# Context products of the upper head groups: triangular diagonal blocks split into 64-row halves

A Trainium2 kernel in raw Bass, reviewed for correctness before it was run.

## The reference

~~~python
import numpy as np
import jax
import jax.numpy as jnp
def _softmax(x, axis=-1):
    return jax.nn.softmax(x, axis=axis)
def _gelu(x):
    return jax.nn.gelu(x, approximate=True)
def _silu(x):
    return jax.nn.silu(x)
def _sigmoid(x):
    return jax.nn.sigmoid(x)
def _layernorm(x, axis=-1, eps=1e-05):
    m = jnp.mean(x, axis=axis, keepdims=True)
    v = jnp.var(x, axis=axis, keepdims=True)
    return (x - m) / jnp.sqrt(v + eps)
def _scatter_add(tgt, idx, src, axis=0):
    return tgt.at[idx].add(src)
def _segment_sum(src, seg, n):
    return jax.ops.segment_sum(src, seg, n)
kernel_name = 'mk_prb_d1_jaxref_r8_0b5f7f'
def setup_inputs(seed: int=0):
    np.random.seed(seed)
    _w = jnp.asarray
    def _L0_attn_setup():
        import jax, jax.numpy as jnp
        import numpy as np
        EMBED = 128
        HEADS = 16
        HD = EMBED // HEADS
        M = 32
        R = 2
        EPS = 1e-06
        C_CONST = 2.0 + EPS
        CHUNK = 64
        def _features(x, omega, quad_nodes, quad_weights):
            B, H, T, D = x.shape
            xn = x / jnp.maximum(jnp.linalg.norm(x, axis=-1, keepdims=True), 1e-12)
            proj = jnp.einsum('bhtd,rhdm->rbhtm', xn, omega)
            s = quad_nodes[:, None, None, None, None]
            sqrt_2s = jnp.sqrt(2.0 * jnp.maximum(s, 0.0))
            arg = jnp.clip(proj * sqrt_2s - s, -20.0, 20.0)
            feat = jnp.exp(arg) / np.sqrt(M).astype(np.float32)
            feat = feat * jnp.sqrt(jnp.maximum(quad_weights, 0.0))[:, None, None, None, None]
            return jnp.transpose(feat, (1, 2, 3, 0, 4)).reshape(B, H, T, R * M)
        key = jax.random.key(seed)
        ks = jax.random.split(key, 4)
        B, T = (2, 256)
        x = jax.random.normal(ks[0], (B, T, EMBED), jnp.float32)
        Wqkv = jax.random.normal(ks[1], (EMBED, 3 * EMBED), jnp.float32) * 0.02
        bqkv = jnp.zeros((3 * EMBED,), jnp.float32)
        Wout = jax.random.normal(ks[2], (EMBED, EMBED), jnp.float32) * 0.02
        bout = jnp.zeros((EMBED,), jnp.float32)
        omega = jax.random.normal(ks[3], (R, HEADS, HD, M), jnp.float32)
        nodes, weights = np.polynomial.laguerre.laggauss(R)
        quad_nodes = jnp.asarray(nodes / C_CONST, jnp.float32)
        quad_weights = jnp.asarray(weights * (C_CONST / 4.0), jnp.float32)
        return {'x': x, 'Wqkv': Wqkv, 'bqkv': bqkv, 'Wout': Wout, 'bout': bout, 'omega': omega, 'quad_nodes': quad_nodes, 'quad_weights': quad_weights}
    _L0_attn_in = _L0_attn_setup()
    def _L0_ffn_setup():
        import jax, jax.numpy as jnp
        import numpy as np
        EPS = 1e-12
        def rms_norm(t, gamma):
            n = jnp.maximum(jnp.linalg.norm(t, axis=-1, keepdims=True), EPS)
            scale = jnp.sqrt(jnp.asarray(t.shape[-1], t.dtype))
            return t / n * scale * gamma
        key = jax.random.key(seed)
        ks = jax.random.split(key, 4)
        b, s, d = (4, 512, 128)
        e, t = (8, 64)
        hidden = 4 * d
        return {'x': jax.random.normal(ks[0], (b, s, d), dtype=jnp.float32), 'gamma_x': jnp.ones((d,), dtype=jnp.float32), 'gamma_slot': jnp.ones((d,), dtype=jnp.float32), 'slot_embeds': jax.random.normal(ks[1], (e, t, d), dtype=jnp.float32), 'w1': jax.random.normal(ks[2], (d, hidden), dtype=jnp.float32) * (1.0 / np.sqrt(d)), 'w2': jax.random.normal(ks[3], (hidden, d), dtype=jnp.float32) * (1.0 / np.sqrt(hidden))}
    _L0_ffn_in = _L0_ffn_setup()
    _d = {'L0_attn_x': _L0_attn_in['x'], 'L0_attn_Wqkv': _L0_attn_in['Wqkv'], 'L0_attn_bqkv': _L0_attn_in['bqkv'], 'L0_attn_Wout': _L0_attn_in['Wout'], 'L0_attn_bout': _L0_attn_in['bout'], 'L0_attn_omega': _L0_attn_in['omega'], 'L0_attn_quad_nodes': _L0_attn_in['quad_nodes'], 'L0_attn_quad_weights': _L0_attn_in['quad_weights'], 'L0_ffn_gamma_x': _L0_ffn_in['gamma_x'], 'L0_ffn_gamma_slot': _L0_ffn_in['gamma_slot'], 'L0_ffn_slot_embeds': _L0_ffn_in['slot_embeds'], 'L0_ffn_w1': _L0_ffn_in['w1'], 'L0_ffn_w2': _L0_ffn_in['w2']}
    _x0 = _d['L0_attn_x']
    _d['L0_attn_x'] = jax.random.normal(jax.random.fold_in(jax.random.key(seed), 1), (16, 256, 128), dtype=_x0.dtype)
    del _x0
    return _d
def reference(L0_attn_x, L0_attn_Wqkv, L0_attn_bqkv, L0_attn_Wout, L0_attn_bout, L0_attn_omega, L0_attn_quad_nodes, L0_attn_quad_weights, L0_ffn_gamma_x, L0_ffn_gamma_slot, L0_ffn_slot_embeds, L0_ffn_w1, L0_ffn_w2):
    def _L0_attn_ref(x, Wqkv, bqkv, Wout, bout, omega, quad_nodes, quad_weights):
        import jax, jax.numpy as jnp
        import numpy as np
        EMBED = 128
        HEADS = 16
        HD = EMBED // HEADS
        M = 32
        R = 2
        EPS = 1e-06
        C_CONST = 2.0 + EPS
        CHUNK = 64
        def _features(x, omega, quad_nodes, quad_weights):
            B, H, T, D = x.shape
            xn = x / jnp.maximum(jnp.linalg.norm(x, axis=-1, keepdims=True), 1e-12)
            proj = jnp.einsum('bhtd,rhdm->rbhtm', xn, omega)
            s = quad_nodes[:, None, None, None, None]
            sqrt_2s = jnp.sqrt(2.0 * jnp.maximum(s, 0.0))
            arg = jnp.clip(proj * sqrt_2s - s, -20.0, 20.0)
            feat = jnp.exp(arg) / np.sqrt(M).astype(np.float32)
            feat = feat * jnp.sqrt(jnp.maximum(quad_weights, 0.0))[:, None, None, None, None]
            return jnp.transpose(feat, (1, 2, 3, 0, 4)).reshape(B, H, T, R * M)
        B, T, C = x.shape
        qkv = x @ Wqkv + bqkv
        q, k, v = jnp.split(qkv, 3, axis=-1)
        resh = lambda t: t.reshape(B, T, HEADS, HD).transpose(0, 2, 1, 3)
        q, k, v = (resh(q), resh(k), resh(v))
        qf = _features(q, omega, quad_nodes, quad_weights)
        kf = _features(k, omega, quad_nodes, quad_weights)
        Fd = R * M
        nc = T // CHUNK
        to_chunks = lambda t, last: t.reshape(B, HEADS, nc, CHUNK, last).transpose(2, 0, 1, 3, 4)
        qc = to_chunks(qf, Fd)
        kc = to_chunks(kf, Fd)
        vc = to_chunks(v, HD)
        def step(carry, inp):
            kv_state, k_state = carry
            q_ch, k_ch, v_ch = inp
            kv_prod = jnp.einsum('bhtf,bhtd->bhtfd', k_ch, v_ch)
            kv_cur = jnp.cumsum(kv_prod, axis=2) + kv_state[:, :, None]
            k_cur = jnp.cumsum(k_ch, axis=2) + k_state[:, :, None]
            ctx = jnp.einsum('bhtf,bhtfd->bhtd', q_ch, kv_cur)
            den = jnp.maximum(jnp.einsum('bhtf,bhtf->bht', q_ch, k_cur), 1e-06)
            out_ch = ctx / den[..., None]
            return ((kv_cur[:, :, -1], k_cur[:, :, -1]), out_ch)
        init = (jnp.zeros((B, HEADS, Fd, HD), jnp.float32), jnp.zeros((B, HEADS, Fd), jnp.float32))
        _, outs = jax.lax.scan(step, init, (qc, kc, vc))
        out = outs.transpose(1, 2, 0, 3, 4).reshape(B, HEADS, T, HD)
        out = out.transpose(0, 2, 1, 3).reshape(B, T, C)
        return out @ Wout + bout
    def _L0_ffn_ref(x, gamma_x, gamma_slot, slot_embeds, w1, w2):
        import jax, jax.numpy as jnp
        import numpy as np
        EPS = 1e-12
        def rms_norm(t, gamma):
            n = jnp.maximum(jnp.linalg.norm(t, axis=-1, keepdims=True), EPS)
            scale = jnp.sqrt(jnp.asarray(t.shape[-1], t.dtype))
            return t / n * scale * gamma
        b, s, d = x.shape
        e, t, _ = slot_embeds.shape
        xn = rms_norm(x, gamma_x)
        se = rms_norm(slot_embeds, gamma_slot)
        logits = jnp.einsum('bsd,etd->bset', xn, se)
        dispatch = jax.nn.softmax(logits, axis=1)
        slots = jnp.einsum('bsd,bset->betd', xn, dispatch)
        h = jax.nn.gelu(slots @ w1, approximate=False)
        processed = h @ w2
        combine = jax.nn.softmax(logits.reshape(b, s, e * t), axis=-1)
        out = jnp.einsum('bnd,bsn->bsd', processed.reshape(b, e * t, d), combine)
        return out
    x = L0_attn_x
    xn = _layernorm(x, axis=-1)
    x = x + _L0_attn_ref(xn, L0_attn_Wqkv, L0_attn_bqkv, L0_attn_Wout, L0_attn_bout, L0_attn_omega, L0_attn_quad_nodes, L0_attn_quad_weights) + _L0_ffn_ref(xn, L0_ffn_gamma_x, L0_ffn_gamma_slot, L0_ffn_slot_embeds, L0_ffn_w1, L0_ffn_w2)
    return x
_drawn_inputs = setup_inputs
def setup_inputs(seed=0):
    import zlib
    import numpy as np
    out = dict(_drawn_inputs(seed))
    spreads = {'L0_attn_bqkv': (0.0, 0.371),
     'L0_attn_bout': (0.0, 0.1),
     'L0_ffn_gamma_x': (1.0, 0.2),
     'L0_ffn_gamma_slot': (1.0, 0.2)}
    factors = {'L0_attn_Wqkv': 7.457,
     'L0_attn_omega': 8.0,
     'L0_attn_quad_nodes': 8.0,
     'L0_attn_quad_weights': 8.0}
    for name, (base, spread) in spreads.items():
        noise = np.random.default_rng([zlib.crc32(name.encode()), seed]).standard_normal(out[name].shape)
        drawn = base * np.exp(spread * noise) if base else spread * noise
        out[name] = jnp.asarray(drawn.astype(out[name].dtype))
    for name, factor in factors.items():
        out[name] = (out[name] * factor).astype(out[name].dtype)
    return out
~~~

## The kernel before

This version passed the check below.

Parts that the change does not touch are left out, as marked.

~~~python
from contextlib import ExitStack
import concourse.bass as bass
from concourse import mybir
F32 = mybir.dt.float32
F32R = mybir.dt.float32r
F16 = mybir.dt.float16
BF16 = mybir.dt.bfloat16
ALU = mybir.AluOpType
ACT = mybir.ActivationFunctionType
AX_X = mybir.AxisListType.X
B, T, C = 16, 256, 128
HEADS, HD = 16, 8
R, M = 2, 32
GROUPS = HEADS // 4
QUADS = 4
TILES = T // 128
SLOTS = 512
NCH = SLOTS // 128
HID = 512
MCH = HID // 128
LN_EPS = 1e-5
NORM_FLOOR = 1e-24
VAR_FLOOR = NORM_FLOOR * LN_EPS / C
DEN_FLOOR = 1e-6
CLIP = 20.0
LOWEST = -3.0e38
KEYS = 32
BLOCKS = (tuple((k, k, k, T, k) for k in range(0, 128, KEYS))
          + tuple((128 + k, k, 128, 128 + k + KEYS, 256) for k in range(0, 128, KEYS)))
LN_EXP = "natural_log_exp_and_others"
GELU = "gelu_and_others"
SQRT = "sqrt_and_others"
# ... lines 33 to 40 left out
def after(eng, sem, value):
    if isinstance(value, int) and value <= 0:
        return
    eng.wait_ge(sem, value)
def hold(eng, sem, value):
    if isinstance(value, int) and value <= 0:
        return
    eng.wait_ge(sem, value)
    eng.nop(nofuse=True)
def v_col(a):
    return (HD + 1) * (a % 2)
def step(b, k):
    i, u = b
    u += k
    return (i + u // 2, u % 2)
def is_row(b, r):
    i, u = b
    return isinstance(i, int) and 2 * i + u == r
def run_rows(eng, row):
    for u in range(2):
        row((0, u), u == 0, True, True)
    with eng.Fori(1, B // 2 - 1) as i:
        for u in range(2):
            row((i, u), False, True, True)
    for u in range(2):
        row((B // 2 - 1, u), False, u == 0, False)
def build(nc, x, Wqkv, bqkv, Wout, bout, omega, nodes, weights, gamma_x, gamma_slot, slot_embeds,
          w1, w2, out):
    with ExitStack() as ctx:
        def sb(name, shape, dt=F32):
            return ctx.enter_context(nc.sbuf_tensor(name, shape, dt))
        def pb(name, shape):
            return ctx.enter_context(nc.psum_tensor(name, shape, F32))
        def sem(name):
            return ctx.enter_context(nc.semaphore(name))
# ... lines 76 to 123 left out
        stack_t = sb("stack_t", [128, 2, TILES, 2, GROUPS, 128], F16)
        vw = sb("vw", [128, 2, TILES, HEADS, 32])
        feat = sb("feat", [128, 4, 2 * T])
        arg = sb("arg", [128, 4, 2 * T])
        s_sb = sb("s_sb", [128, 8, 2, 384])
        ctx_sb = sb("ctx_sb", [128, 2, T])
        den = sb("den", [128, TILES, HEADS])
# ... lines 131 to 219 left out
        mb_ok = sem("mb_ok")
        cx_ok = sem("cx_ok")
        cs_ok = sem("cs_ok")
        ct_ok = sem("ct_ok")
# ... lines 224 to 251 left out
        VE, VL, VY, VT, SG, NQ, NM, NL, NY, NT, CS, CT_ = range(12)
        def stacked(a):
            return stack[:, :, :, :, :, a, :].rearrange("p j k g u d -> p (j k g u) d")
        def parted():
            return qk_n[:, :, :].rearrange("p j (h d) -> p (j h) d", d=16)
        def home(b, g):
            if is_row(b, B - 1):
                return (x01, p_s)[g][:, :, 384:512]
            if g == 1 and is_row(b, B - 2):
                return x23[:, 1, 0:256].rearrange("p (j t) -> p j t", j=TILES)
            if g == 1:
                return x01[:, 1, 0:256].rearrange("p (j t) -> p j t", j=TILES)
            return p_s[:, :, 384:512]
        def heads_out(b):
            return p_t if is_row(b, B - 1) else x23
        def quarter(rows, q):
            v = rows.rearrange("(a p) c -> p a c", p=32)
            return v[:, q:8 - q:7 - 2 * q, :]
        def omega_part(t, r):
# ... lines 271 to 295 left out
        def _(sp):
# ... lines 297 to 316 left out
            def place(b, k):
# ... lines 318 to 320 left out
                return sp.snap(i * (2 * T) + (u + k) * T)
            def spread(dst, src, n):
                return sp.dma_start(dst[:, :], src.rearrange("(a n) -> a n", a=1).broadcast_to([dst.shape[0], n]))
            for q in range(2):
                sp.dma_start(xin[32 * q:32 * q + 32, 0, :, :], quarter(x[0:T, :], q)).then_inc(d_x[0], 16)
            for h in range(2):
                sp.dma_start(se_rows[:, 2 * h:2 * h + 2, :], slot_embeds[256 * h:256 * h + 256, :].rearrange(
                    "(c p) d -> p c d", p=128)).then_inc(d_se[h], 16)
            for dst, src in ((gx_col, gamma_x), (gs_col, gamma_slot)):
                sp.dma_start(dst[:, :], src.rearrange("(a n) -> a n", n=1)).then_inc(d_gs, 16)
            sp.wait_ge(om_zero, 1)
            load_omega(sp)
# ... lines 333 to 347 left out
            def row(b, first, nxt, nxt2):
                if nxt2:
                    load_x(step(b, 2), place(b, 2))
                if not first:
                    turn_stack(b)
                if not first and not is_row(b, 1):
                    store(step(b, -2), place(b, -2))
            run_rows(sp, row)
# ... lines 356 to 362 left out
        LATE = 2
        @block.gpsimd
        def _(pool):
            pool.memset(ident[:, :], 1.0).then_inc(pool_id, 1)
            pool.wait_ge(pool_id, 1)
            pool.affine_select(out=ident[:, :], in_=ident[:, :], compare_op=ALU.is_equal, fill=0.0, base=0,
                               pattern=[[-1, 128]], channel_multiplier=1).then_inc(pool_id, 1)
            for dst, src, got in ((weight_c, weights, d_wt), (node_c, nodes, d_col)):
                for h in range(2):
                    pool.dma_start(dst[64 * h:64 * h + 64, :],
                                   src.rearrange("(r m n) -> r m n", m=1, n=1).broadcast_to([R, M, 1])
                                   ).then_inc(got, 16)
# ... lines 375 to 392 left out
            for a in range(4):
                one = v_col(a) + HD
                last = pool.memset(vw[:, :, :, QUADS * a:QUADS * a + QUADS, one:one + 1], 1.0)
            last.then_inc(vz_const, 1)
            pool.wait_ge(vz_const, 2)
# ... lines 398 to 403 left out
            def place_v(b):
                hold(pool, qkvs_ok, count(b, 1, 1))
                hold(pool, cx_ok, count(b, 4, -4))
                for a in range(4):
                    heads = slice(QUADS * a, QUADS * a + QUADS)
                    c = 256 + 32 * a
                    last = pool.tensor_copy(vw[:, b[1], :, heads, v_col(a):v_col(a) + HD],
                                            qkv[:, :, c:c + 32].rearrange("p j (h d) -> p j h d", d=HD))
                last.then_inc(v_ok, 1)
            def mask_pair(b, p):
                hold(pool, ev_ok, count(b, 2, p - 5))
                v = s_sb[:, p, :, :].rearrange("p k (a t) -> p k a t", t=128)[:, :, 0:3:2, :]
                m = causal[:, :].rearrange("p (k a t) -> p k a t", k=1, t=128)[:, :, 0:3:2, :].broadcast_to(
                    [128, 2, 2, 128])
                pool.tensor_tensor(v, v, m, ALU.mult).then_inc(mb_ok, 1)
            def mask_b(b, p):
                hold(pool, eb_ok, count(b, 6, p + 1))
                v = s_sb[:, p, 1, :].rearrange("p (a t) -> p a t", t=128)[:, 0:3:2, :]
                m = causal[:, :].rearrange("p (a t) -> p a t", t=128)[:, 0:3:2, :]
                pool.tensor_tensor(v, v, m, ALU.mult).then_inc(mb_ok, 1)
# ... lines 424 to 469 left out
            pool.wait_ge(te_ok, 1)
            v = s_sb[:, 6, 1, :].rearrange("p (a t) -> p a t", t=128)[:, 0:3:2, :]
            m = causal[:, :].rearrange("p (a t) -> p a t", t=128)[:, 0:3:2, :]
            pool.tensor_tensor(v, v, m, ALU.mult).then_inc(mb_ok, 1)
        @block.scalar
        def _(act):
# ... lines 476 to 482 left out
            def xt_high(b):
                after(act, tr_ok, count(b, 1, 1))
                src = x23 if is_row(b, 1) else x01
                nc.scalar.activation(xt_hi[:, b[1], :], src[:, 0, 0:T], ACT.Copy).then_inc(xth_ok, 1)
            def qk_root(b):
# ... lines 488 to 499 left out
            def evac_b(b, p):
                after(act, sb_ok, count(b, 8, p + 1))
                after(act, cx_ok, count(b, 4, p // 2 - 3))
                nc.scalar.activation(s_sb[:, p, 1, :], (p_s, p_t)[p % 2][:, 1, 0:384], ACT.Copy).then_inc(eb_ok, 1)
            def evac_pair(b, p):
                after(act, sa_ok, count(b, 8, p + 1))
                after(act, sb_ok, count(b, 8, p + 1))
                after(act, cx_ok, count(b, 4, p // 2 - 3))
                nc.scalar.activation(s_sb[:, p, :, :], (p_s, p_t)[p % 2][:, :, 0:384], ACT.Copy).then_inc(ev_ok, 1)
            def ctx_copy(b, g):
                after(act, cx_ok, count(b, 4, 2 * g + 2))
                after(act, ct_ok, count(b, 1, 0))
                nc.scalar.activation(ctx_sb[:, g, :].rearrange("p (j t) -> p j t", j=TILES), home(b, g),
                                     ACT.Copy).then_inc(cs_ok, 1)
            def attn_copy(b):
# ... lines 515 to 531 left out
            def proc_copy(b, h):
                after(act, pr_ok, count(b, 2, h + 1))
                nc.scalar.activation(proc[:, 2 * h:2 * h + 2, 0:C],
                                     x01[:, h, 0:256].rearrange("p (c d) -> p c d", d=C), ACT.Copy).then_inc(prs_ok, 1)
            def spread(dst, src, n):
                return act.dma_start(dst[:, :], src.rearrange("(a n) -> a n", a=1).broadcast_to([dst.shape[0], n]))
            for q in range(2, 4):
                act.dma_start(xin[32 * q:32 * q + 32, 0, :, :], quarter(x[0:T, :], q)).then_inc(d_x[0], 16)
# ... lines 540 to 612 left out
            def row(b, first, nxt, nxt2):
# ... lines 614 to 623 left out
                if nxt2:
                    ln_root(b2)
                if not nxt:
                    ctx_copy(bp, 1)
                slots_high(b)
# ... lines 629 to 650 left out
                feature_exp(b, 3)
                if not nxt:
                    proc_copy(b, 0)
                    proc_copy(b, 1)
# ... lines 655 to 657 left out
                evac_b(b, 5)
                if not nxt:
                    attn_copy(bp)
            run_rows(act, row)
            last_row = (B // 2 - 1, 1)
            act.wait_ge(sb_ok, 8 * B - 1)
            nc.scalar.activation(s_sb[:, 6, 1, :], p_s[:, 1, 0:384], ACT.Copy).then_inc(te_ok, 1)
            ctx_copy(last_row, 0)
            ctx_copy(last_row, 1)
# ... lines 667 to 672 left out
        def _(dve):
# ... lines 674 to 708 left out
            def xt_low(b):
                after(dve, xth_ok, count(b, 1, 1))
                src = x23 if is_row(b, 1) else x01
                nc.vector.tensor_tensor(xt_lo[:, b[1], :], src[:, 0, 0:T], xt_hi[:, b[1], :].bitcast(F32),
                                        ALU.subtract).then_inc(xtl_ok, 1)
# ... lines 714 to 740 left out
            def evac_a(b, p):
                after(dve, sa_ok, count(b, 8, p + 1))
                after(dve, cx_ok, count(b, 4, p // 2 - 3))
                nc.vector.tensor_tensor(s_sb[:, p, 0, :], (p_s, p_t)[p % 2][:, 0, 0:384], causal[:, :],
                                        ALU.mult).then_inc(ea_ok, 1)
            def ctx_norm(b):
                after(dve, ct_ok, count(b, 1, 1))
                t = heads_out(b)[:, 0, :].rearrange("p (g j q r) -> p g j q r", g=2, j=TILES, q=QUADS)
                for j in range(TILES):
                    last = nc.vector.tensor_scalar(
                        den[:, j, :].rearrange("p (g k q) -> p g q k", g=2, q=QUADS),
                        t[:, :, j, :, HD:HD + 10:9], DEN_FLOOR, None, ALU.max)
                last.then_inc(dn_ok, 1)
# ... lines 754 to 757 left out
                for a in range(4):
                    rows = t[:, a // 2, :, :, v_col(a):v_col(a) + HD]
                    rn = rden[:, :, QUADS * a:QUADS * a + QUADS].rearrange("p j (q d) -> p j q d", d=1).broadcast_to(
                        [128, TILES, QUADS, HD])
                    last = nc.vector.tensor_tensor(
                        attn[:, :, 32 * a:32 * a + 32].rearrange("p j (q d) -> p j q d", d=HD), rows, rn, ALU.mult)
                last.then_inc(at_ok, 1)
            def token_maximum(b, j):
# ... lines 766 to 803 left out
            b0, b1 = (0, 0), (0, 1)
            nc.vector.memset(s_sb[:, 0, 0, :], 0.0).then_inc(s_zero, 1)
            nc.vector.memset(omega_f[:, :, :], 0.0).then_inc(om_zero, 1)
            nc.vector.memset(vw[:, :, :, :, :], 0.0).then_inc(vz_const, 1)
            ln_stats(b0)
            ln_newton(b0)
# ... lines 810 to 832 left out
                                    ALU.mult).then_inc(se_ok, 1)
            dve.wait_ge(d_gs, 32)
            nc.vector.scalar_tensor_tensor(g_col[:, :], gs_col[:, :], float(C) ** 0.5, gx_col[:, :], ALU.mult,
                                           ALU.mult).then_inc(gs_s, 1)
            dve.wait_ge(d_rows, 16)
            qkv_bias(b0)
            squares(dve, b0)
            qk_norms(b0)
            dve.wait_ge(f_root, 1)
            nc.vector.tensor_scalar(coef_pos[:, :], coef[:, :], 1e-30, None, ALU.max).then_inc(f_pos, 1)
            dve.wait_ge(se_h, 1)
            nc.vector.scalar_tensor_tensor(se_lo[:, :], x01[:, 1, :], g_col[:, 0:1], se_hi[:, :].bitcast(F32),
                                           ALU.mult, ALU.subtract).then_inc(se_l, 1)
            qk_newton(b0)
            qk_apply(dve, b0)
            def first_row():
                b, b2 = b0, step(b0, 2)
                token_maximum(b, 0)
                stack_low(dve, b0)
                token_maximum(b, 1)
                slot_maxima(b)
                ln_stats(b1)
                dve.wait_ge(d_col, 32)
                nc.vector.tensor_scalar(f_low[:, :], node_c[:, :], -CLIP, None, ALU.add)
                nc.vector.tensor_scalar(f_high[:, :], node_c[:, :], CLIP, None, ALU.add)
                dve.wait_ge(f_ln, 1)
                nc.vector.tensor_tensor(f_bias[:, :], coef_ln[:, :], node_c[:, :], ALU.subtract).then_inc(f_ok, 1)
                ln_newton(b1)
                ln_scale(b1)
                slots_norm(b, 0)
                xt_low(b1)
                slots_norm(b, 1)
                clip(b, 0)
                slots_low(b)
                clip(b, 1)
                qkv_bias(b1)
                evac_a(b, 0)
                evac_a(b, 1)
                qk_norms(b1)
                ln_stats(b2)
                evac_a(b, 2)
                evac_a(b, 3)
                clip(b, 2)
                ln_newton(b2)
                ln_scale(b2)
                qk_newton(b1)
                clip(b, 3)
                xt_low(b2)
                add_experts(b)
                evac_a(b, 4)
                evac_a(b, 5)
            def row(b, first, nxt, nxt2):
                if first:
                    first_row()
                    return
                b1, b2, bp = step(b, 1), step(b, 2), step(b, -1)
                for j in range(TILES):
                    token_maximum(b, j)
                slot_maxima(b)
                if nxt2:
                    ln_stats(b2)
                clip(b, 0)
                slots_norm(b, 0)
                slots_norm(b, 1)
                clip(b, 1)
                if nxt:
                    qkv_bias(b1)
                evac_a(b, 0)
                evac_a(b, 1)
                slots_low(b)
                if nxt:
                    qk_norms(b1)
                evac_a(b, 2)
                evac_a(b, 3)
                if nxt:
                    qk_newton(b1)
                if nxt2:
                    ln_newton(b2)
                if nxt2:
                    ln_scale(b2)
                clip(b, 2)
                if nxt:
                    ctx_norm(bp)
                clip(b, 3)
                if nxt:
                    add_experts(b)
                else:
                    ctx_norm(bp)
                if nxt2:
                    xt_low(b2)
                if nxt:
                    add_attention(bp)
                evac_a(b, 4)
                evac_a(b, 5)
            run_rows(dve, row)
            last_row = (B // 2 - 1, 1)
            for p, u, done in ((6, 0, sa_ok), (7, 0, sa_ok), (7, 1, sb_ok)):
                dve.wait_ge(done, 8 * (B - 1) + p + 1)
                nc.vector.tensor_tensor(s_sb[:, p, u, :], (p_s, p_t)[p % 2][:, u, 0:384], causal[:, :],
                                        ALU.mult).then_inc(tl_ok, 1)
            add_attention((B // 2 - 1, 0))
            ctx_norm(last_row)
            add_experts(last_row)
            add_attention(last_row)
        @block.tensor
        def _(pe):
            def three(dst, a_hi, a_lo, w_hi, w_lo, start, stop):
                for i, (a, w) in enumerate(((a_hi, w_hi), (a_hi, w_lo), (a_lo, w_hi))):
                    mm = nc.tensor.matmul(dst, a, w, start=start and i == 0, stop=stop and i == 2,
                                          skip_group_check=True)
                return mm
            def transposes(b):
                after(pe, xg_ok, count(b, 1, 1))
                after(pe, prs_ok, count(b, 2, -3))
                if is_row(b, 1):
                    pe.wait_ge(ec_ok, 1)
                dst = x23 if is_row(b, 1) else x01
                for j in range(TILES):
                    mm = nc.tensor.transpose(dst[:, 0, 128 * j:128 * j + 128], xg[:, b[1], j, 0:C], ident[:, :])
                mm.then_inc(tr_ok, 1)
            def qkv_product(b):
                after(pe, xtl_ok, count(b, 1, 1))
                after(pe, xth_ok, count(b, 1, 1))
                after(pe, ec_ok, count(b, 1, 0))
                for j in range(TILES):
                    sl = slice(128 * j, 128 * j + 128)
                    three(x23[:, j, 0:384], xt_hi[:, b[1], sl], xt_lo[:, b[1], sl], wqkv_hi[:, :], wqkv_lo[:, :],
                          True, True).then_inc(qkv_ok, 1)
            def project(b, g):
                after(pe, d_st, count(b, 16, 16))
                if g == 0:
                    hold(pe, ev_ok, count(b, 2, -1))
                    hold(pe, cs_ok, count(b, 2, -1))
                elif g == 1:
                    hold(pe, ev_ok, count(b, 2, 0))
                else:
                    hold(pe, ea_ok, count(b, 6, g + 1))
                    hold(pe, eb_ok, count(b, 6, g + 1))
                for u, done in enumerate((ft_ok, fg_ok)):
                    rows = slice(64 * u, 64 * u + 64)
                    nc.tensor.matmul((p_s, p_t)[g % 2][:, u, :], omega_st[rows, g, :],
                                     stack_t[rows, b[1], :, :, g, :].rearrange("p j k t -> p k j t"), start=True,
                                     stop=True).then_inc(done, 1)
            def scores(b, p):
                after(pe, fe_ok, count(b, 4, p // 2 + 1))
                if p in (0, 1, 4, 5):
                    hold(pe, cl_ok, count(b, 4, (1, 2, 0, 0, 3, 4)[p]))
                else:
                    hold(pe, ea_ok, count(b, 6, p - 1))
                    hold(pe, eb_ok, count(b, 6, p - 1))
                dst = (p_s, p_t)[p % 2]
                for keys, rows, lo, hi, o in BLOCKS:
                    for u, done in enumerate((sa_ok, sb_ok)):
                        f = feat[64 * u:64 * u + 64, p % 4, :]
                        mm = nc.tensor.matmul(dst[rows:rows + KEYS, u, o:o + hi - lo], f[:, T + keys:T + keys + KEYS],
                                              f[:, lo:hi], start=True, stop=True, skip_group_check=True)
                        if keys == T - KEYS:
                            mm.then_inc(done, 1)
            def context(b, a):
                dst = home(b, a // 2)
                one_bank = a // 2 == 1 and not is_row(b, B - 1)
                for kt, j in ((0, 0), (0, 1), (1, 1)):
                    for q in range(QUADS):
                        p = 2 * a + q // 2
                        o = 128 * (kt + j)
                        mm = nc.tensor.matmul(dst[32 * q:32 * q + 32, j, :], vw[:, b[1], kt, QUADS * a + q, :],
                                              s_sb[:, p, q % 2, o:o + 128],
                                              start=(kt == 0 and a % 2 == 0 and not (one_bank and j == 1)),
                                              stop=(kt == j and a % 2 == 1), skip_group_check=True)
                mm.then_inc(cx_ok, 1)
            def lump_low(b, last):
                after(pe, v_ok, count(b, 1, 1))
                after(pe, ea_ok, count(b, 6, 4))
                after(pe, mb_ok, count(b, 8, 4))
                if last:
                    pe.wait_ge(prs_ok, 2 * B)
                else:
                    after(pe, ev_ok, count(b, 2, 1))
                context(b, 0)
                context(b, 1)
            def lump_high(b, last):
                after(pe, ea_ok, count(b, 6, 6))
                if last:
                    pe.wait_ge(tl_ok, 3)
                    pe.wait_ge(mb_ok, 8 * B - 1)
                else:
                    after(pe, mb_ok, count(b, 8, 8))
                    if is_row(b, B - 2):
                        pe.wait_ge(ec_ok, B)
                    else:
                        after(pe, slv_ok, count(b, 2, 4))
                context(b, 2)
                context(b, 3)
            def ctx_transposed(b):
                after(pe, cs_ok, count(b, 2, 2))
                if is_row(b, B - 1):
                    pe.wait_ge(tl_ok, 3)
                else:
                    after(pe, ge_ok, count(b, 2, 4))
                for g in range(2):
                    for j in range(TILES):
                        o = 256 * g + 128 * j
                        mm = nc.tensor.transpose(heads_out(b)[:, 0, o:o + 128], ctx_sb[:, g, 128 * j:128 * j + 128], ident[:, :])
                mm.then_inc(ct_ok, 1)
            def attn_back(b):
                after(pe, at_ok, count(b, 1, 1))
                for j in range(TILES):
                    mm = nc.tensor.transpose(heads_out(b)[:, 1, 128 * j:128 * j + 128], attn[:, j, :], ident[:, :])
                mm.then_inc(ab_ok, 1)
            def attention_out(b):
                after(pe, as_ok, count(b, 1, 1))
                for j in range(TILES):
                    mm = nc.tensor.matmul(heads_out(b)[:, 1, 256 + 128 * j:384 + 128 * j], attn_t[:, 128 * j:128 * j + 128],
                                          wout_sb[:, :], start=True, stop=True, skip_group_check=True)
                mm.then_inc(wo_ok, 1)
            def logits_tokens(b, nxt):
                if nxt and not is_row(b, 0):
                    after(pe, xth_ok, count(b, 1, 2))
                    after(pe, xtl_ok, count(b, 1, 2))
                else:
                    after(pe, xth_ok, count(b, 1, 1))
                    after(pe, xtl_ok, count(b, 1, 1))
                after(pe, prs_ok, count(b, 2, 0))
                hi, lo = xt_hi[:, b[1], :], xt_lo[:, b[1], :]
                for j in range(TILES):
                    sl = slice(128 * j, 128 * j + 128)
                    three(x01[:, j, :], hi[:, sl], lo[:, sl], se_hi[:, :], se_lo[:, :], True, False).then_inc(lg_ok, 1)
            def logits_turned(b):
                after(pe, lc_ok, count(b, 2, 2))
                for c in range(NCH):
                    if c % 2 == 0:
                        after(pe, (o1_ok, o2_ok)[c // 2], count(b, 1, -(c // 2)))
                    for j in range(TILES):
                        o = T * (c % 2) + 128 * j
                        mm = nc.tensor.matmul(x23[:, c // 2, o:o + 128], log_sb[:, j, 128 * c:128 * c + 128],
                                              ident[:, :], start=(j == 0 and c % 2 == 0), stop=False,
                                              is_transpose=True, skip_group_check=True)
                    if c % 2 == 1:
                        mm.then_inc(lt_ok, 1)
            def shift(b):
                after(pe, mx_ok, count(b, 2, 2))
                for j in range(TILES):
                    for c in range(NCH):
                        mm = nc.tensor.matmul(x01[:, j, 128 * c:128 * c + 128],
                                              maxima[:, c:c + 1].broadcast_to([128, 128]), neg_ident[:, :],
                                              start=False, stop=True, skip_group_check=True)
                    mm.then_inc(shd_ok, 1)
                ni = neg_ident[:, :].rearrange("p (a t) -> p a t", a=1).broadcast_to([128, 2, 128])
                for h in range(2):
                    for j in range(TILES):
                        v = x23[:, h, :].rearrange("p (c t) -> p c t", c=2)[:, :, 128 * j:128 * j + 128]
                        mm = nc.tensor.matmul(v, maxima[:, 4 + j:5 + j].broadcast_to([128, 128]), ni,
                                              start=False, stop=True, skip_group_check=True)
                mm.then_inc(shc_ok, 1)
            def slot_sums(b, half):
                after(pe, ed_ok, count(b, 2, 2))
                for c in (2 * half, 2 * half + 1):
                    for j in range(TILES):
                        mm = nc.tensor.matmul(x01[:, half, 129 * (c % 2):129 * (c % 2) + 129],
                                              disp[:, j, 128 * c:128 * c + 128], xg[:, b[1], j, :],
                                              start=(j == 0), stop=(j == TILES - 1), skip_group_check=True)
                mm.then_inc(sl_ok, 1)
            def slots_transposed(b):
                after(pe, slv_ok, count(b, 2, 2))
                for c in range(NCH):
                    mm = nc.tensor.transpose(x01[:, 0, 128 * c:128 * c + 128], slot_v[:, c, :], ident[:, :])
                mm.then_inc(slt_ok, 1)
            def hidden(b, first, nxt, half):
                if half == 0:
                    after(pe, sll_ok, count(b, 1, 1))
                    after(pe, slh_ok, count(b, 1, 1))
                elif nxt:
                    after(pe, qkvs_ok, count(b, 1, 2))
                else:
                    after(pe, ec_ok, count(b, 1, 1))
                    after(pe, cs_ok, count(b, 2, 0))
                for m in (2 * half, 2 * half + 1):
                    if m == 1 and not first:
                        after(pe, cs_ok, count(b, 2, 0))
                    sl = slice(128 * m, 128 * m + 128)
                    mm = three((x01, x23)[half][:, m % 2, :], w1_hi[:, sl], w1_lo[:, sl], slot_hi[:, :],
                               slot_lo[:, :], True, True)
                mm.then_inc(hd_ok, 1)
            def processed_low(b, parts):
                after(pe, ge_ok, count(b, 2, 1))
                for m in parts:
                    for c in range(NCH):
                        o = 128 * (c % 2)
                        nc.tensor.matmul(x01[:, c // 2, o:o + 128], hid_t[:, m, 128 * c:128 * c + 128],
                                         w2_sb[:, m, :], start=(m == 0 and c % 2 == 0), stop=False,
                                         skip_group_check=True)
            def processed_high(b):
                after(pe, ge_ok, count(b, 2, 2))
                for c in range(NCH):
                    o = 128 * (c % 2)
                    for m in (2, 3):
                        mm = nc.tensor.matmul(x01[:, c // 2, o:o + 128], hid_t[:, m, 128 * c:128 * c + 128],
                                              w2_sb[:, m, :], start=False, stop=(m == 3), skip_group_check=True)
                    if c % 2 == 1:
                        mm.then_inc(pr_ok, 1)
            def combine(b, chunks):
                after(pe, ec_ok, count(b, 1, 1))
                after(pe, at_ok, count(b, 1, 0))
                for c in chunks:
                    if c % 2 == 0:
                        after(pe, prs_ok, count(b, 2, c // 2 + 1))
                    for j in range(TILES):
                        mm = nc.tensor.matmul(x23[:, 0, 129 * j:129 * j + 129], comb_t[:, c, 128 * j:128 * j + 128],
                                              proc[:, c, :], start=(c == 0 and j == 0), stop=(c == NCH - 1),
                                              skip_group_check=True)
                if c == NCH - 1:
                    mm.then_inc(fi_ok, 1)
            def zeros(n):
                for u in range(n):
                    nc.tensor.matmul(p_s[:, u % 2, 0:384], ident[:, :], s_sb[:, 0, 0, :], start=True, stop=True)
            b0, b1 = (0, 0), (0, 1)
            pe.wait_ge(pool_id, 2)
            pe.wait_ge(s_zero, 1)
            zeros(5)
            transposes(b0)
            pe.wait_ge(wq_split, 2)
            qkv_product(b0)
            pe.wait_ge(se_ok, 1)
            for c in range(NCH):
                mm = nc.tensor.transpose(x01[:, 1, 128 * c:128 * c + 128], se_n[:, c, :], ident[:, :])
            mm.then_inc(se_t, 1)
            zeros(4)
            pe.wait_ge(vz_const, 2)
            pe.wait_ge(pool_id, 11)
            def first_row():
                b, b2 = b0, step(b0, 2)
                pe.wait_ge(se_h, 1)
                pe.wait_ge(se_l, 1)
                logits_tokens(b, True)
                zeros(3)
                logits_turned(b)
                zeros(1)
                shift(b)
                slot_sums(b, 0)
                transposes(b1)
                slot_sums(b, 1)
                pe.wait_ge(d_dup, 64)
                pe.wait_ge(om_s, 3)
                project(b, 0)
                project(b, 1)
                slots_transposed(b)
                qkv_product(b1)
                pe.wait_ge(w1_split, 1)
                pe.wait_ge(w1_s, 1)
                pe.wait_ge(d_late, 16 * LATE)
                hidden(b, True, True, 0)
                scores(b, 0)
                scores(b, 1)
                hidden(b, True, True, 1)
                scores(b, 2)
                scores(b, 3)
                processed_low(b, (0,))
                project(b, 2)
                project(b, 3)
                processed_low(b, (1,))
                processed_high(b)
                combine(b, (0, 1, 2, 3))
                transposes(b2)
                scores(b, 4)
                scores(b, 5)
            def row(b, first, nxt, nxt2):
# ... lines 1199 to 1205 left out
                logits_turned(b)
                lump_low(bp, False)
                shift(b)
                project(b, 0)
# ... lines 1210 to 1214 left out
                else:
                    lump_high(bp, False)
                slots_transposed(b)
                scores(b, 0)
                scores(b, 1)
                if nxt:
                    lump_high(bp, False)
                scores(b, 2)
                scores(b, 3)
# ... lines 1224 to 1237 left out
                scores(b, 5)
                if not nxt:
                    attn_back(bp)
            run_rows(pe, row)
# ... lines 1242 to 1244 left out
            attention_out((B // 2 - 1, 0))
            lump_low(last_row, True)
            lump_high(last_row, True)
            combine(last_row, (0,))
            ctx_transposed(last_row)
# ... lines 1250 to 1252 left out
_INS = ['L0_attn_x', 'L0_attn_Wqkv', 'L0_attn_bqkv', 'L0_attn_Wout', 'L0_attn_bout', 'L0_attn_omega',
        'L0_attn_quad_nodes', 'L0_attn_quad_weights', 'L0_ffn_gamma_x', 'L0_ffn_gamma_slot',
        'L0_ffn_slot_embeds', 'L0_ffn_w1', 'L0_ffn_w2']
def kernel(**inputs):
# ... lines 1257 to 1259 left out
    from concourse.bass_utils import run_bass_kernel_spmd as _run
    nc = _bacc.Bacc("TRN2", target_bir_lowering=False, num_devices=1)
    shapes = {'L0_attn_x': (B * T, C), 'L0_ffn_slot_embeds': (SLOTS, C)}
    arrays, args = {}, []
    for name in _INS:
# ... lines 1265 to 1268 left out
        args.append(nc.dram_tensor(f"in_{name}_dram", a.shape, _mybir.dt.from_np(a.dtype), kind="ExternalInput").ap())
    args.append(nc.dram_tensor("out_0_dram", (B * T, C), _mybir.dt.float32, kind="ExternalOutput").ap())
# ... lines 1271 to 1274 left out
~~~

## The change

The diagonal score blocks are triangular, so a quarter of each 128x128 block multiplies zeros. For head groups 2 and 3, the new `context_halves` computes the two corner pieces that need only 64 keys as 64-row matmuls, in opposite halves of the PE array so that they can overlap. The remaining columns are then added with full 128-key matmuls. PSUM destinations, the start rule for one-bank and two-bank homes, and the two `cx_ok` increments per call are meant to stay as they were.

~~~diff
--- before.py
+++ after.py
@@ -999,8 +999,29 @@
                                               s_sb[:, p, q % 2, o:o + 128],
                                               start=(kt == 0 and a % 2 == 0 and not (one_bank and j == 1)),
                                               stop=(kt == j and a % 2 == 1), skip_group_check=True)
                 mm.then_inc(cx_ok, 1)
+            def context_halves(b, g):
+                dst = home(b, g)
+                one_bank = not is_row(b, B - 1)
+                for a in (2 * g, 2 * g + 1):
+                    for t in range(2):
+                        rows = slice(64 * t, 64 * t + 64)
+                        o = 320 * t
+                        for q in range(QUADS):
+                            nc.tensor.matmul(dst[32 * q:32 * q + 32, t, 64 * t:64 * t + 64],
+                                             vw[rows, b[1], t, QUADS * a + q, :],
+                                             s_sb[rows, 2 * a + q // 2, q % 2, o:o + 64],
+                                             start=(a % 2 == 0 and not (one_bank and t == 1)), stop=False,
+                                             skip_group_check=True)
+                for a in (2 * g, 2 * g + 1):
+                    for kt, j, lo, hi in ((0, 0, 64, 128), (0, 1, 0, 128), (1, 1, 0, 64)):
+                        for q in range(QUADS):
+                            o = 128 * (kt + j)
+                            mm = nc.tensor.matmul(dst[32 * q:32 * q + 32, j, lo:hi], vw[:, b[1], kt, QUADS * a + q, :],
+                                                  s_sb[:, 2 * a + q // 2, q % 2, o + lo:o + hi], start=False,
+                                                  stop=(kt == j and a % 2 == 1), skip_group_check=True)
+                    mm.then_inc(cx_ok, 1)
             def lump_low(b, last):
                 after(pe, v_ok, count(b, 1, 1))
                 after(pe, ea_ok, count(b, 6, 4))
                 after(pe, mb_ok, count(b, 8, 4))
@@ -1020,10 +1041,9 @@
                     if is_row(b, B - 2):
                         pe.wait_ge(ec_ok, B)
                     else:
                         after(pe, slv_ok, count(b, 2, 4))
-                context(b, 2)
-                context(b, 3)
+                context_halves(b, 1)
             def ctx_transposed(b):
                 after(pe, cs_ok, count(b, 2, 2))
                 if is_row(b, B - 1):
                     pe.wait_ge(tl_ok, 3)
~~~

## The check

The check is the build for the chip, then a run in the instruction-level simulator with its race detector on. The run must end, and the outputs must be finite and agree with the reference within bounds. The ways it can end:

A. it passes
B. a data race: two accesses to the same memory (SBUF, PSUM or DRAM) that nothing orders, a PSUM bank conflict among them
C. a semaphore race: a wait that different increments can meet, or an increment or clear that is not ordered with a wait and can change what the wait sees
D. deadlock or hang: instructions wait on each other for ever, whether the build finds the cycle, the simulator stops, or the run times out
E. NaN or inf turns up in an output or on the way
F. wrong values: finite, but they differ from the reference by more than the check allows
G. a read of memory that was never written or still holds another tile's data, or an access out of bounds
H. the build refuses the kernel: no space, an operand or instruction that the hardware rules do not allow, or a check of the builder such as low-precision accumulation
I. the chip stops the program with an error

## The review, before the run

**Which keys may be dropped.** `quarter` places token block q in tile 0 and block 7-q in tile 1, so tile 1 runs backwards in blocks of 32. `BLOCKS` agrees: tile 1 keys at `128 + k` cover queries 128 to `128 + k + KEYS`, stored from column 256.
- In tile 0, queries 0..63 need only keys 0..63. The code uses rows 0:64 and columns 0:64.
- In tile 1, queries 64..127 need only key rows 64..127. The code uses rows 64:128 and `o = 320`, which is 256+64.
- The omitted rectangles are rows 64:128 by columns 0:64, and rows 0:64 by columns 320:384. Both are wholly masked, so nothing is lost.

**Coverage.** The second loop adds (0,0) columns 64..127, (0,1) columns 0..127 and (1,1) columns 0..63. With the halves, every home element gets exactly its needed products for both a=2 and a=3. The reads are a subset of the old ones, so no new uninitialised read appears.

**Written bits, one-bank home.** For a=2, t=0, each quadrant's start matmul clears the whole bank on that quadrant.
- Columns 0:64 are written then. The t=1 matmul, without start, finds clear bits at 192:256 and overwrites. a=3 accumulates onto both.
- In the second loop (0,0) finds 64:128 clear and overwrites.
- (0,1) covers 128:256, where 128:192 is clear and 192:256 is set, so one matmul overwrites one half and adds in the other. This is right under per-column bits.
- (1,1) then adds.

The old one-bank path already relied on a start clearing columns it did not write.

**Written bits, last row.** The home is `p_s[:, :, 384:512]`, two banks. `one_bank` is false, so t=0 and t=1 each start their own bank. `one_bank` ignores `g`, but the only call is `context_halves(b, 1)`.

**Stop flags.** Columns 0:64 of j=0 and 64:128 of j=1 never see stop=True. The PSUM page of the Trainium skill says the last-matmul flag has no observable effect. `logits_tokens` already signals `lg_ok` from an unstopped group. In later rows `hidden` rewrites these banks in full with `skip_group_check` before an unskipped transpose reaches them, and in the last row `p_s` is not written again in the code shown.

**Semaphores.** Each call still gives `cx_ok` two increments, so four per row.
- The third increment follows all a=2 reads of pairs 4 and 5, which is what `evac_*` needs through `count(b, 4, p // 2 - 3)` (-1 for p=4,5).
- The fourth follows all reads of pairs 6 and 7, of `vw`, and all writes to the home. It serves `ctx_copy(b, 1)` and `place_v`.
- The waits on `ea_ok`, `mb_ok`, `tl_ok`, `slv_ok` and `ec_ok` at the head of `lump_high` are unchanged and precede the first new matmul. `v_ok` was already awaited in `lump_low`.

**Shapes and operands.** K=64 at rows 0 or 64 with 32 output partitions at 32q is the shape `scores` already uses, also in fp32. Both operands start on the same partition.

**Least trusted place.** In the one-bank home, t=0 (row tile 0) and t=1 (row tile 64) write the same bank and the same quadrant, only four matmuls apart. The PSUM page says that overlapping writes from different row tiles into one bank and quadrant raise a collision on silicon. `scores` and `project` avoid this by giving each `u` its own bank; here only the last row does.

This is a real hardware hazard. Whether the check reports it depends on whether the race detector treats matmuls of one in-order PE stream as able to collide. The old `context` signals four column tiles from the last matmul alone and passed, which points to PE program order being trusted. That does not prove that no bank check on row tiles exists.

A smaller doubt is the matmul over mixed written bits, which no visible earlier code needed.

Chances: A 57, B 34, C 1, D 1, E 1, F 3, G 1, H 1, I 1.

Forecast: A.

## The result

The version failed with a data race.

~~~text
PsumBankConflict: PSUM bank conflict (core 0): PE WRITE(x01) and the earlier PE WRITE(x01) both use PSUM bank 5, partitions 0-31, and nothing orders them: the earlier instruction is PE instruction #350 and engine PE is only synchronized with PE instructions through #307. PSUM collision: two Tensor Engine matmuls from different row tiles (stationary operands at SBUF partitions 0 and 64, tiling mode 64x32) write the same PSUM bank quadrant (partitions 0-31 and 0-31) without ordering. The PE array runs different row tiles of one tiling mode concurrently; on trn2 this is NRT error 1004 (PSUM_COLLISION) at 4 or more fp32 columns per matmul and silently wrong sums at 1-2 columns. Order the two with a semaphore wait, or put them on different banks. (neuron-cc's scheduler fences such pairs, in a pass concourse does not run; Tile serializes the accesses to each PSUM bank.)
Prior Instruction I-2686 :  PE Matmult wait:S[slv_ok]>=4 out=[dt.float32@x01_set+512:[[1024, 32], [1, 64]]] in=[dt.float32@s_sb_set+3072:[[6144, 64], [1, 64]], dt.float32@vw_set+256:[[2048, 64], [1, 32]]] start_tensor_calc=True stop_tensor_calc=False tile_size=(64, 32) tile_position=(0, 0) 
Current Instruction I-2690 :  PE Matmult out=[dt.float32@x01_set+704:[[1024, 32], [1, 64]]] in=[dt.float32@s_sb_set+396608:[[6144, 64], [1, 64]], dt.float32@vw_set+131840:[[2048, 64], [1, 32]]] start_tensor_calc=False stop_tensor_calc=False tile_size=(64, 32) tile_position=(64, 0) 
~~~

## Why

**The fault.** In `context_halves`, the loop `for t in range(2)` takes its operands from `rows = slice(64 * t, 64 * t + 64)`. The t=0 matmuls are therefore in row tile 0 and the t=1 matmuls in row tile 64. Their destination is `dst[32 * q:32 * q + 32, t, 64 * t:64 * t + 64]`.

For every row except the last, `home(b, 1)` returns 256 adjacent columns, of `x01[:, 1, 0:256]` or `x23[:, 1, 0:256]`, viewed as two tiles of 128. That is one PSUM bank, so both t values write the same bank and, for equal q, the same 32 partitions. No wait stands between them.

**The two instructions named.** The strides in the message give 1024 fp32 per partition for `x01`, 6144 for `s_sb` and 2048 for `vw`.
- I-2686 writes `x01` at 512, which is `x01[:, 1, 0]`. It reads `s_sb` at 3072 = 4·768, which is pair 4, u=0, o=0. It reads `vw` at 256 = 8·32, which is head 8 in tile 0. This is a=2, t=0, q=0.
- I-2690 writes at 704 = 512 + 128 + 64. It reads `s_sb` at 396608 = 64·6144 + 3072 + 320, and `vw` at 131840 = 64·2048 + 512 + 256. This is a=2, t=1, q=0.

The four q matmuls of t=0 are I-2686 to I-2689, so I-2690 is the first matmul of t=1. The tile positions printed are (0, 0) and (64, 0), both in mode (64, 32). The columns are disjoint, 0..63 against 192..255, but the rule goes by bank and quadrant.

The `vw` offset means `b[1]` is 0. With the wait `slv_ok>=4`, this points to row 0's `lump_high`, called while the PE handles row 1, the first possible call. The row is inferred, because the definition of `count` is left out.

**Why no wait helps.** All waits of `lump_high` come before I-2686, and the first of the new matmuls carries the `slv_ok` wait. A wait there cannot order I-2686 before I-2690. The message says the same: the earlier write is PE instruction #350, and PE is synchronized with itself only through #307.

**What has nothing to do with it.** The dropped triangles, the start flags and the two `cx_ok` increments play no part in the report. The old `context` could not show this conflict within itself, because it always used all 128 rows, a single row tile.

**Repair.** None is shown. The smallest one supported keeps the halves only where the home has two banks:

`if is_row(b, B - 1): context_halves(b, 1)`, otherwise `context(b, 2)` and `context(b, 3)`. Not run.

In the last row the home is `p_s[:, :, 384:512]`, where t=0 and t=1 use separate banks, as u does in `scores`. All other rows return to code that passed. This removes the reported pair rather than silencing the check, but most of the intended gain goes with it.

The other cure the message names is a semaphore wait. In the order as written it would have to stand between t=0 and t=1 of each a, and also between t=1 of a=2 and t=0 of a=3, which alternate row tiles in the same bank. That would give up the overlap. Not run.

**Not settled.** The report names one conflict only. Whether the 128-row matmuls of the second loop would also be reported against the 64-row ones is open, since the message speaks of row tiles of one tiling mode. The last row of the first repair keeps that mix. No comparison of this version's values is shown, so the mixed written-bits accumulation remains untested here.

## On a chip

It would probably do harm. The PSUM page of the Trainium skill reports error 1004 on trn2 for two matmuls from different row tiles of one tiling mode into one bank and quadrant at 4 or more fp32 columns, and these write 64. Whether these particular matmuls, four apart, would overlap on every run was not measured.

## The review in hindsight

The review named the exact cause as its least trusted place, with the right bank, quadrant and row tiles, and still chose A.

The step that went wrong is: "The old `context` signals four column tiles from the last matmul alone and passed, which points to PE program order being trusted." It took that pass as evidence about row tiles without checking that the old code had more than one. `context` reads `vw[:, b[1], kt, ...]` and `s_sb[:, p, ...]` over all 128 partitions, so it uses one row tile, and its four column tiles write four different quadrants. Completion signalled by the last matmul says nothing about two row tiles writing one bank at once.

The code held better evidence, which the review itself listed: `scores` and `project` give each 64-row half its own bank by indexing with `u`. With the documented rule and no wait between t=0 and t=1, the suspicion was not closed by any line.

## What to carry to other kernels

When a matmul is split along its contraction rows into parts at partitions 0 and 64, list for each part the PSUM bank and the 32-partition quadrants it writes. Check whether parts in different row tiles meet in one bank and quadrant with no semaphore wait between them. The vendor's wording on the PSUM page is stricter: different row tiles are not able to access the same bank at the same time, with no exception for quadrants. Disjoint columns and PE program order are not enough. A pass of the unsplit code says nothing here, because it used only one row tile.
